# A change to a kernel

A Trainium2 kernel in raw Bass. Each change is traced through the code before it is run; then its result is given, and at the end why.

## The inputs

From the reference program:

~~~python
kernel_name = 'mk_gnn_resnorm_d2_gnn_r32_6c8cea'
~~~

The reference program's inputs, by name, type and shape:

~~~text
x: float32 [3125, 128]
src: int32 [103125]
dst: int32 [103125]
edge_attr_3: float32 [103125, 3]
edge_weight: float32 [103125]
L0_gnn_Wq: float32 [128, 128]
L0_gnn_bq: float32 [128]
L0_gnn_Wk: float32 [128, 128]
L0_gnn_bk: float32 [128]
L0_gnn_Wv: float32 [128, 128]
L0_gnn_bv: float32 [128]
L0_gnn_Wskip: float32 [128, 128]
L0_gnn_bskip: float32 [128]
L0_gnn_Wout: float32 [128, 128]
L0_gnn_bout: float32 [128]
L0_gnn_ln1_w: float32 [128]
L0_gnn_ln1_b: float32 [128]
L0_gnn_W1: float32 [512, 128]
L0_gnn_b1: float32 [512]
L0_gnn_W2: float32 [128, 512]
L0_gnn_b2: float32 [128]
L0_gnn_ln2_w: float32 [128]
L0_gnn_ln2_b: float32 [128]
L1_gnn_W_up0: float32 [32, 32]
L1_gnn_W_up1: float32 [32, 32]
L1_gnn_mlp_w0: float32 [8, 64]
L1_gnn_mlp_b0: float32 [64]
L1_gnn_mlp_w1: float32 [64, 64]
L1_gnn_mlp_b1: float32 [64]
L1_gnn_mlp_w2: float32 [64, 128]
L1_gnn_mlp_b2: float32 [128]
L1_gnn_W_out0: float32 [64, 32]
L1_gnn_W_out1: float32 [64, 32]
~~~

## The kernel

This version passes the check below. Parts that the changes do not touch are left out, as marked.

~~~python
from contextlib import ExitStack
import concourse.bass as bass
from concourse import mybir
import numpy as np
P = 128
F32 = mybir.dt.float32
BF16 = mybir.dt.bfloat16
I32 = mybir.dt.int32
U32 = mybir.dt.uint32
ALU = mybir.AluOpType
ACT = mybir.ActivationFunctionType
AX = mybir.AxisListType
ET = mybir.EngineType
N, E, D, H, C, HID = 3125, 103125, 128, 4, 32, 512
EPS = 1e-5
NB = 8
QT = 4
QC = QT * P
NQ = -(-E // (P * QT))
NT = NQ * QT
BQ = 8
BT = BQ * QT
STARTS = [*range(0, 193, BQ), 197]
STOPS = STARTS[1:] + [NQ]
BATCHES = len(STARTS)
# ... lines 26 to 32 stand in the diff
NW = NODE_TILES * P
TABLE_TILES = -(-N // P)
CT = 4
CW = CT * P
CUTS = [0, 1, 5, 9, 13, 17, 21, 24, 25]
NCH = len(CUTS) - 1
GE = NT * P // 16
EC = 256
EMB_STEPS = -(-GE // EC)
REAL = -(-E // P)
HS = BT + 1
BIG = 1e38
assert NQ % 2 == 0 and H * BT == P and NT * P >= E and 4 * NT <= NW
assert all(0 < e - s <= BQ for s, e in zip(STARTS, STOPS)) and QT * (NQ - 1) < REAL
K_ID, K_IOTA, K_NEGB, K_LN, K_EPS, K_NEGP = 0, 128, 256, 257, 258, 259
# ... lines 48 to 52 left out
def batch_of(q):
    return max(b for b in range(BATCHES) if STARTS[b] <= q)
def steps_at(q):
    for b in range(BATCHES):
# ... lines 57 to 71 left out
def weigh_slots():
    slots, slot = [], 0
    while len(slots) < NQ:
        for _ in range(2 if slot in DOUBLES or slot >= NQ else 1):
            j = len(slots)
            if j < NQ and slot >= STOPS[batch_of(j)] + CHAIN:
# ... lines 78 to 83 left out
LAST_SLOT = weigh_slot(NQ - 1) + 2
assert all(weigh_slot(STARTS[b - 1] - 1) <= STOPS[b] for b in range(2, BATCHES))
SUMS = 3
SKIPS = [*range(20, 34, 2)]
XROWS = [*range(36, 64, 2)]
def weighed(q):
    return [j for j in range(NQ) if weigh_slot(j) == q]
def added(q):
    return weighed(q - 1)
def build(nc, a, out):
    with ExitStack() as ctx:
        def sb(name, shape, dt=F32):
            return ctx.enter_context(nc.sbuf_tensor(name, shape, dt))
        def sem(name):
            return ctx.enter_context(nc.semaphore(name))
        def slot_sems(name, n):
            return [sem(f"{name}{i}") for i in range(n)]
        def dram(name, shape, dt=F32):
            return nc.dram_tensor(name, shape, dt, kind="Internal").ap()
        q_tab = dram("q_tab", [NW, D])
        kv_tab = dram("kv_tab", [TABLE_TILES * P, 2 * D])
# ... lines 105 to 111 stand in the diff
        wqkv = sb("wqkv", [P, 3 * D])
        bqkv = sb("bqkv", [P, 3 * D])
        xT = sb("xT", [P, NW])
        src_col = sb("src_col", [P, NT], I32)
        base_i = sb("base_i", [P, NT], I32)
        nrel = sb("nrel", [P, NT])
        yvec = sb("yvec", [P, NT * 3])
        acc = sb("acc", [P, 2, NW])
        rows = sb("rows", [P, RING * QT * 2 * D])
# ... lines 121 to 127 stand in the diff
        alpha = sb("alpha", [P, 2, P])
        scr = sb("scr", [P, P + 1])
        fw = sb("fw", [P, P])
        bw = sb("bw", [P, P])
        same = sb("same", [P, P + 1])
        masks = sb("masks", [P, P + 1])
        dst_lanes = sb("dst_lanes", [P, P + 2], I32)
        tile_max = sb("tile_max", [P, 2, H * HS])
        tile_sum = sb("tile_sum", [P, 2, H * HS])
        sum_fw = sb("sum_fw", [P, H * HS])
        sum_bw = sb("sum_bw", [P, H * HS + 2])
        row_fw = sb("row_fw", [P, H * HS])
        row_bw = sb("row_bw", [P, H * HS + 2])
        ends = sb("ends", [P, 2, 2, H * HS], I32)
# ... lines 142 to 155 left out
        ps = ctx.enter_context(nc.psum_tensor("ps", [P, 8, 512], F32))
        ident = consts[:, K_ID:K_ID + P]
        iota = consts[:, K_IOTA:K_IOTA + P]
        def vec(j, n=1):
            return vecs[:, j:j + n]
        def wt(off, n=P):
            return weights[:, off:off + n]
        accf = acc[:].rearrange("p m n -> p (m n)")
        emb = weights[:, 0:2 * EC].rearrange("p (b n) -> p b n", b=2)
        late = accf[:, 0:4 * NT]
        r_col, r_over, ysq0, ysq1 = [late[:, j * NT:(j + 1) * NT] for j in range(4)]
        dst_i = exb[:].rearrange("p a t f -> p (a t f)")[:, 0:NT].bitcast(I32)
        msgf = msg0[:].rearrange("p a t f -> p (a t f)")
        b2f = msgf[:, 0:3 * D].rearrange("p (k f) -> p k f", k=3)
        b2p = msgf[:, 3 * D:3 * D + 192].bitcast(BF16).rearrange("p (k f) -> p k f", k=3)
# ... lines 171 to 178 stand in the diff
        hot_of = hots[:].rearrange("p (s t e) -> p s t e", s=HOTS, t=QT)
        hiddens = hotf[:, 0:8 * QC].rearrange("p (b m n) -> p b m n", b=2, m=4)
        convs = hotf[:, 8 * QC:10 * QC].rearrange("p (b n) -> p b n", b=2)
        u1 = hotf[:, 10 * QC:12 * QC].rearrange("p (b t f) -> p b t f", b=2, f=D)
        u2 = hotf[:, 15 * QC:16 * QC].rearrange("p (t f) -> p t f", f=D)
        out2T = hotf[:, 12 * QC:14 * QC].rearrange("p (b n) -> p b n", b=2)
        zT = hotf[:, 14 * QC:15 * QC]
        xc = acc[:, 0, 0:TABLE_TILES * P].rearrange("p (t f) -> p t f", f=D)
        skipT = xT[:]
        wskip = wqkv[:, 0:D]
        z = xT[:, 0:TABLE_TILES * P].rearrange("p (t f) -> p t f", f=D)
# ... lines 190 to 192 left out
        resid = rowsf[:, 0:2 * QC].rearrange("p (b t f) -> p b t f", b=2, f=D)
# ... lines 194 to 201 left out
        upr = rowsf[:, 0:RING * QC].rearrange("p (s t f) -> p s t f", s=RING, t=QT)
        MA = hotf[:, 0:2 * QC].rearrange("p (b t f) -> p b t f", b=2, t=QT)
        MB = hotf[:, 2 * QC:4 * QC].rearrange("p (b t f) -> p b t f", b=2, t=QT)
        h1s = hotf[:, 4 * QC:6 * QC].rearrange("p (b n) -> p b n", b=2)
        h2s = hotf[:, 6 * QC:8 * QC].rearrange("p (b n) -> p b n", b=2)
        embb = hotf[:, 8 * QC:10 * QC].rearrange("p (b n) -> p b n", b=2)
        vy = hotf[:, 10 * QC:10 * QC + 2 * 384].rearrange("p (b t f) -> p b t f", b=2, t=QT)
        ub = hotf[:, 12 * QC:12 * QC + 256].rearrange("p (b t f) -> p b t f", b=2, t=QT)
        tb = hotf[:, 13 * QC:13 * QC + 512].rearrange("p (b t f) -> p b t f", b=4, t=QT)
        hot2 = hotT[:]
        ld = {k: sem("ld_" + k) for k in ("w", "graph", "const", "src", "r", "attr", "b2", "weights", "lanes", "ends", "dense")}
        far_in, emb_out = slot_sems("far_in", 2), slot_sems("emb_out", 2)
# ... lines 214 to 220 stand in the diff
        rows_in, q_in = slot_sems("rows_in", RING), slot_sems("q_in", 4)
        square_ready, hot_ready, squareT_ready, hotT_ready = sem("square_ready"), sem("hot_ready"), sem("squareT_ready"), sem("hotT_ready")
        qe_ready, prod_ready, score_ready = sem("qe_ready"), sem("prod_ready"), sem("score_ready")
        scr_mm, mask_ready, local_ready, ends_mm, ends_sb = (
            sem("scr_mm"), sem("mask_ready"), sem("local_ready"), sem("ends_mm"), sem("ends_sb"))
        row_ready, grown_ready, carry_sb, back_mm, back_sb, less_ready, carried_ready, ratio_ready = (
            sem("row_ready"), sem("grown_ready"), sem("carry_sb"), sem("back_mm"), sem("back_sb"), sem("less_ready"), sem("carried_ready"), sem("ratio_ready"))
        total_ready, shift_ready, ex_ready, probs_mm, skip_mm, skip_sb = (
            sem("total_ready"), sem("shift_ready"), sem("ex_ready"), sem("probs_mm"), sem("skip_mm"), sem("skip_sb"))
        msg_ready, sum_ready, acc_zero, acc_step = (
            sem("msg_ready"), sem("sum_ready"), sem("acc_zero"), sem("acc_step"))
        conv = sem("conv")
        prep_mm, prep_sb, xb_ready = sem("prep_mm"), sem("prep_sb"), sem("xb_ready")
        out1_mm, u1_sb, y_ready, turn1_mm, out2_sb, h_mm, h_sb, mlp_mm, u2_sb = (
            sem("out1_mm"), sem("u1_sb"), sem("y_ready"), sem("turn1_mm"), sem("out2_sb"), sem("h_mm"), sem("h_sb"), sem("mlp_mm"), sem("u2_sb"))
        za_ready, z_ready, turn2_mm, zT_sb, up_mm, up_sb, x_ready = (
            sem("za_ready"), sem("z_ready"), sem("turn2_mm"), sem("zT_sb"), sem("up_mm"), sem("up_sb"), sem("x_ready"))
        up_out = slot_sems("up_out", 2)
        stats = sem("stats")
# ... lines 240 to 242 left out
        h1_mm, h1_sb, h2_mm, h2_sb, w_mm = sem("h1_mm"), sem("h1_sb"), sem("h2_mm"), sem("h2_sb"), sem("w_mm")
        hot2_ready, u_ready, vy_ready, t1_ready, t2_ready, w_used, msgs_ready, g_used = (
            sem("hot2_ready"), sem("u_ready"), sem("vy_ready"), sem("t1_ready"), sem("t2_ready"), sem("w_used"), sem("msgs_ready"), sem("g_used"))
        sum2_ready, acc2_step, acc2_zero = sem("sum2_ready"), sem("acc2_step"), sem("acc2_zero")
        fin_mm, fin_sb, fin_ready, fin_out = sem("fin_mm"), sem("fin_sb"), sem("fin_ready"), sem("fin_out")
        pairs = [range(2 * g, min(2 * g + 2, TABLE_TILES)) for g in range(-(-TABLE_TILES // 2))]
        fours = [range(4 * g, min(4 * g + 4, NODE_TILES)) for g in range(-(-NODE_TILES // 4))]
        assert len(fours) == 7
        def chunk_tiles(j):
            return range(CUTS[j], CUTS[j + 1])
        def width(j):
            return len(chunk_tiles(j)) * P
        def node_cols(j):
            return slice(CUTS[j] * P, CUTS[j + 1] * P)
        def count(j):
            return len(chunk_tiles(j))
        def gathers_to(q):
            return 16 * sum(len(real_tiles(i)) for i in range(q % RING, q + 1, RING))
        def tile_cols(t):
            return slice(t * P, (t + 1) * P)
        def chain_bank(b):
            return (0, 3)[b % 2]
        def adds_before(j):
            return 1 + QT * j + len([s for s in STARTS[1:] if s < j])
        block = ctx.enter_context(nc.Block())
        @block.sync
        def _(sp):
            sp.dma_start(wqkv[:], a["wqkv"]).then_inc(ld["w"], 16)
            sp.dma_start(bqkv[:], a["bqkv"].partition_broadcast(P)).then_inc(ld["w"], 16)
            for j in range(4):
                cs = slice(j * NW // 4, (j + 1) * NW // 4)
                sp.dma_start(xT[:, cs], a["xT"][:, cs]).then_inc(ld_x[j], 16)
            sp.dma_start(dst_i, a["dst_col"]).then_inc(ld["graph"], 16)
            sp.dma_start(base_i[:], a["dst_first"].partition_broadcast(P)).then_inc(ld["graph"], 16)
            sp.dma_start(consts[:], a["consts"]).then_inc(ld["const"], 16)
            sp.dma_start(src_col[:], a["src_col"]).then_inc(ld["src"], 16)
            sp.dma_start(r_col, a["r_col"]).then_inc(ld["r"], 16)
            for g, tiles in enumerate(pairs):
                sp.wait_ge(kv_sb, g + 1)
                sp.dma_start(kv_tab[tiles[0] * P:(tiles[-1] + 1) * P, :].rearrange("(t p) f -> p t f", p=P),
                             kv_stage[:, g % 8, 0:len(tiles) * 2 * D].rearrange("p (t f) -> p t f", f=2 * D)).then_inc(kv_out[g % 8], 16)
            sp.dma_start(dst_rows, a["dst_rows"]).then_inc(ld["graph"], 16)
            sp.dma_start(first_rows, a["first_rows"]).then_inc(ld["graph"], 16)
            for g, tiles in enumerate(fours):
# ... lines 287 to 302 stand in the diff
                for k in range(QT):
                    sp.dma_start(qwin[:, q % 4, k, :], q_tab[bass.ds(base[k], P), :]).then_inc(q_in[q % 4], 16)
            def batch_rows(b):
                if b:
                    sp.wait_ge(mask_ready, 4 * b - 2)
                sp.dma_start(dst_lanes[:], a["dst_lanes"][b * P:(b + 1) * P, :]).then_inc(ld["lanes"], 16)
                sp.dma_start(ends[0:1].rearrange("p k a n -> p (k a n)"), a["tile_ends"][b:b + 1, :]).then_inc(ld["ends"], 16)
            def emb_cols(i):
                return i * EC, min(EC, GE - i * EC)
            def spread_lengths(i):
                at, n = emb_cols(i)
                if i >= 2:
                    sp.wait_ge(emb_out[i % 2], 16 * (i // 2))
                sp.dma_start(emb[:, i % 2, 0:n], r_far.rearrange("(g n) -> g n", g=16)[:, at:at + n].unsqueeze(1)
                             .to_broadcast([16, NB, n])).then_inc(far_in[i % 2], 16)
            def store_embedding(i):
                at, n = emb_cols(i)
                sp.wait_ge(emb_ready, i + 1)
                sp.dma_start(emb_rows.rearrange("k (g n) -> g k n", g=16)[:, :, at:at + n],
                             emb[:, i % 2, 0:n]).then_inc(emb_out[i % 2], 16)
            for q in range(NQ):
# ... lines 324 to 329 stand in the diff
                    sp.dma_start(r_far.rearrange("(p n) -> p n", p=P), r_col).then_inc(r_out, 16)
                if q == 5:
                    sp.wait_ge(r_out, 16)
                if emb_step(q, 6) is not None:
                    spread_lengths(emb_step(q, 6))
                if q == 14:
                    sp.dma_start(row_vecs[:].rearrange("p k f -> p (k f)"), a["row_vecs"].partition_broadcast(P)).then_inc(ld["dense"], 16)
                if q == 18:
                    sp.wait_ge(yprep, 12)
                    sp.dma_start(xc.rearrange("p t f -> p (t f)"), a["x_rows"]).then_inc(ld_x[0], 16)
                if q == 26:
                    sp.dma_start(xb[:].rearrange("p t f -> p (t f)"), a["x_rows"]).then_inc(ld_x[1], 16)
# ... lines 342 to 347 left out
                if q + 1 in STOPS[1:-1]:
                    batch_rows(STOPS.index(q + 1))
                if q == NQ - 8:
# ... lines 351 to 353 left out
            batch_rows(BATCHES - 1)
# ... lines 355 to 358 left out
            for n in range(NQ // 2):
                if n >= 2:
                    sp.wait_ge(h1_mm, n - 1)
                units = emb_rows[:, 2 * n * QC:(2 * n + 2) * QC].rearrange("k (q s c) -> k q s c", q=2, s=2)
# ... lines 363 to 365 left out
            for j in range(NCH):
                sp.wait_ge(fin_ready, j + 1)
                tiles = chunk_tiles(j)
                full = [t for t in tiles if (t + 1) * P <= N]
# ... lines 370 to 372 left out
                for t in tiles[len(full):]:
# ... lines 374 to 376 left out
        def _(pool):
# ... lines 378 to 380 left out
            for q in range(NQ):
# ... lines 382 to 385 left out
                for k in real_tiles(q):
                    t = q * QT + k
                    nc.gpsimd.indirect_dma_start(
                        kvr[:, q % RING, k, :], None, kv_tab,
                        bass.IndirectOffsetOnAxis(src_col[:, t:t + 1].bitcast(U32), 0)).then_inc(rows_in[q % RING], 16)
# ... lines 391 to 395 left out
            for q in range(NQ):
                if q >= RING:
                    pool.wait_ge(g_used, q - RING + 1)
                for k in real_tiles(q):
                    t = q * QT + k
                    nc.gpsimd.indirect_dma_start(
                        upr[:, q % RING, k, :], None, up_tab,
                        bass.IndirectOffsetOnAxis(src_col[:, t:t + 1].bitcast(U32), 0)).then_inc(rows_in[q % RING], 16)
        @block.tensor
        def _(pe):
            pe.wait_ge(ld["w"], 32)
            for g, tiles in enumerate(pairs):
                for j in range(4):
                    if tiles[0] == 0 or (tiles[0] * P <= j * NW // 4 < (tiles[-1] + 1) * P):
                        if j * NW // 4 < (tiles[-1] + 1) * P:
                            pe.wait_ge(ld_x[j], 16)
                if g >= 4:
                    pe.wait_ge(kv_sb, g - 3)
                for k, t in enumerate(tiles):
                    mm = pe.matmul(ps[:, g % 4, 2 * D * k:2 * D * (k + 1)], xT[:, tile_cols(t)], wqkv[:, D:3 * D], start=True, stop=True)
                mm.then_inc(kv_mm, 1)
            for g, tiles in enumerate(fours):
                if g >= 4:
                    pe.wait_ge(q_sb, g - 3)
                for k, t in enumerate(tiles):
                    mm = pe.matmul(ps[:, 4 + g % 4, D * k:D * (k + 1)], xT[:, tile_cols(t)], wqkv[:, 0:D], start=True, stop=True)
                mm.then_inc(q_mm, 1)
# ... lines 423 to 431 stand in the diff
                    mm = pe.matmul(ps[:, 1 + q % 2, k * P:(k + 1) * P], hotT[:, q % TURNS, k, :], qwin[:, q % 4, k, :], start=True, stop=True)
                mm.then_inc(qe_ready, 1)
            def sums(j):
                pe.wait_ge(msg_ready, j + 1)
                pe.wait_ge(hot_ready, j + 1)
                if j >= SUMS:
                    pe.wait_ge(acc_step, adds_before(j - SUMS + 1))
                for k in range(QT):
                    mm = pe.matmul(ps[:, 4 + j % SUMS, k * P:(k + 1) * P], msg0[:, j % 3, k, :], hot_of[:, j % HOTS, k, :], start=True, stop=True)
# ... lines 441 to 448 stand in the diff
                pe.wait_ge(ld["weights"], 16)
                pe.wait_ge(skip_sb, len(fours))
                pe.matmul(ps[:, 7, 0:P], centring[:], wt(W_UP), start=True, stop=True).then_inc(prep_mm, 1)
            one = ident[0:1, 0:1]
            def chain(b, step):
                bank = chain_bank(b)
                if step == 0:
                    pe.wait_ge(score_ready, STOPS[b])
                    if pads_to(b):
                        pe.wait_ge(pad_ready, pads_to(b))
                    if b >= 2:
                        pe.wait_ge(msg_ready, bank_free(b))
                    pe.transpose(ps[:, bank, 0:P], alpha[:, b % 2, :], ident).then_inc(scr_mm, 1)
                if step in (1, 4):
                    pe.wait_ge(local_ready, 4 * b + (2 if step == 1 else 4))
                    pe.transpose(ps[0:1, bank, P:2 * P], fw[:, P - 1:P], ident)
                    pe.transpose(ps[0:1, bank, 2 * P:3 * P], bw[:, 0:1], ident).then_inc(ends_mm, 1)
                if step in (2, 5):
                    pe.wait_ge(row_ready, 4 * b + (2 if step == 2 else 4))
                    if step == 5:
                        pe.wait_ge(ratio_ready, 3 * b + 3)
                    from_fw, from_bw = (row_fw, row_bw) if step == 2 else (sum_fw, sum_bw)
                    for h in range(H):
                        lanes = ps[BT * h:BT * (h + 1), bank, :]
                        pe.matmul(lanes[:, 3 * P:3 * P + 1], from_fw[0:1, HS * h:HS * h + BT], one, start=True, stop=True)
                        mm = pe.matmul(lanes[:, 3 * P + 1:3 * P + 2], from_bw[0:1, HS * h + 2:HS * h + 2 + BT], one, start=True, stop=True)
                        if step == 5:
                            mm = pe.matmul(lanes[:, 3 * P + 2:3 * P + 3], ratio[0:1, 1, h:h + 1].to_broadcast([1, C]), one, start=True, stop=True)
                    mm.then_inc(back_mm, 1)
# ... lines 478 to 487 stand in the diff
                    sums(j)
                for step in steps[1:]:
                    chain(b, step)
                if q in SKIPS:
                    skip(SKIPS.index(q))
                if q == NQ + 2:
                    prepare()
            pe.wait_ge(prep_sb, 1)
            pe.wait_ge(acc_step, adds_before(NQ))
            def first_out(j):
                pe.wait_ge(conv, j + 1)
                if j:
                    pe.wait_ge(u1_sb, j)
                for k, t in enumerate(chunk_tiles(j)):
                    to = ps[:, 2, k * P:(k + 1) * P]
                    mm = pe.matmul(to, convs[:, j % 2, k * P:(k + 1) * P], wt(W_OUT), start=True, stop=True)
                mm.then_inc(out1_mm, 1)
            def turn1(j):
# ... lines 506 to 508 left out
                for k in range(count(j)):
                    mm = pe.transpose(ps[:, 3, k * P:(k + 1) * P], u1[:, j % 2, k, :], ident)
# ... lines 511 to 517 left out
            def mlp(j, ks):
# ... lines 519 to 521 left out
                for k in ks:
                    to = ps[:, 6, k * P:(k + 1) * P]
                    for m in range(HID // P):
                        mm = pe.matmul(to, hiddens[:, j % 2, m, k * P:(k + 1) * P], wt(W_2 + m * P), start=(m == 0), stop=(m == HID // P - 1))
                if ks and ks[-1] == count(j) - 1:
                    mm.then_inc(mlp_mm, 1)
            def turn2(j):
# ... lines 529 to 531 left out
                for k, t in enumerate(chunk_tiles(j)):
                    mm = pe.transpose(ps[:, 1, k * P:(k + 1) * P], z[:, t, :], ident)
# ... lines 534 to 575 left out
            def edge_weights(q):
# ... lines 577 to 580 left out
                to = ps[:, 2 + q % 2, :].rearrange("p (s k f) -> p k s f", s=2, k=2)
                pe.matmul(ps[:, 2 + q % 2, :], ones3[0:3, :], b2rep[0:3].rearrange("p t f -> p (t f)"),
                          start=True, stop=False, skip_group_check=True)
                for k in range(2):
                    mm = pe.matmul(to[:, k], h2s[:, u, (2 * half + k) * P:(2 * half + k + 1) * P],
# ... lines 586 to 600 left out
            for n in range(NQ // 2):
                ahead = n + 1 < NQ // 2
# ... lines 603 to 611 left out
            sum_quad(NQ - 1)
            for j in range(NCH):
                if j == 0:
                    pe.wait_ge(acc2_step, QT * NQ + 1)
                if j >= 4:
                    pe.wait_ge(fin_sb, j - 3)
                for k, t in enumerate(chunk_tiles(j)):
                    to = ps[:, j % 4, k * P:(k + 1) * P]
                    pe.matmul(to, acc[:, 0, tile_cols(t)], wt(W_OA), start=True, stop=False)
                    mm = pe.matmul(to, acc[:, 1, tile_cols(t)], wt(W_OB), start=False, stop=True)
                mm.then_inc(fin_mm, 1)
        @block.scalar
        def _(act):
            def one_hots(q, to, squared, ready):
                for k in range(QT):
                    op = nc.scalar.activation(to[:, k, :], iota, ACT.Square, bias=nrel[:, q * QT + k:q * QT + k + 1])
                op.then_inc(square_ready, 1)
                act.wait_ge(square_ready, squared)
                nc.scalar.activation(to, to, ACT.Relu, bias=1.0, scale=-1.0).then_inc(ready, 1)
            def make_hots(q):
                if q >= HOTS:
# ... lines 633 to 643 stand in the diff
                act.wait_ge(skip_mm, i + 1)
                cols = slice(fours[i][0] * P, (fours[i][-1] + 1) * P)
                nc.scalar.activation(skipT[:, cols], ps[:, 7, 0:len(fours[i]) * P], ACT.Identity, bias=vec(V_BSKIP)).then_inc(skip_sb, 1)
            def prepare():
                act.wait_ge(ld["weights"], 16)
                last_of = wt(W_M2, 2 * P).rearrange("p (s f) -> p s f", s=2)[:, :, 96:128]
                nc.scalar.mul(last_of, last_of, 1.0 / np.sqrt(3).item()).then_inc(const_ready, 1)
                nc.scalar.mul(weights[:, W_OA:W_OB + D], weights[:, W_OA:W_OB + D], 1.0 / (8.0 * 16.0)).then_inc(const_ready, 1)
                act.wait_ge(qe_ready, NQ)
                act.wait_ge(prep_mm, 1)
                nc.scalar.copy(wup, ps[:, 7, 0:P]).then_inc(prep_sb, 1)
            def per_head(row):
                return row.rearrange("p (h t) -> p h t", h=H)
            def chain(b, step):
# ... lines 658 to 663 left out
                if step == 2:
# ... lines 665 to 667 left out
                    nc.scalar.activation(less[0:1, :], grown[0:1, 1, :], ACT.Exp, scale=-1.0 / np.sqrt(C).item()).then_inc(less_ready, 1)
                    nc.scalar.copy(per_head(tile_max[0:1, 0, :])[:, :, 0], per_head(row_fw[0:1, :])[:, :, BT]).then_inc(carry_sb, 1)
                if step == 3:
                    act.wait_ge(shift_ready, 2 * b + 1)
                    nc.scalar.activation(scr[:, 0:P], scr[:, 0:P], ACT.Exp, scale=1.0 / np.sqrt(C).item()).then_inc(ex_ready, 1)
# ... lines 673 to 680 left out
            act.wait_ge(rel_ready, 1)
            for q in range(-3, LAST_SLOT):
# ... lines 683 to 689 left out
                if q + 3 < NQ:
                    turned(q + 3)
                if q in SKIPS:
                    skipped(SKIPS.index(q))
# ... lines 694 to 696 left out
                if q == NQ + 2:
                    prepare()
                i = emb_step(q, 10)
                if i is not None:
                    act.wait_ge(far_in[i % 2], 16 * (i // 2 + 1))
                    nc.scalar.activation(emb[:, i % 2, :], emb[:, i % 2, :], ACT.Square, bias=consts[:, K_NEGB:K_NEGB + 1],
                                         scale=float(NB - 1)).then_inc(emb_sq, 1)
                i = emb_step(q, 11)
                if i is not None:
                    act.wait_ge(emb_sq, i + 1)
                    nc.scalar.activation(emb[:, i % 2, :], emb[:, i % 2, :], ACT.Exp, bias=consts[:, K_LN:K_LN + 1],
                                         scale=-0.5).then_inc(emb_ready, 1)
            act.wait_ge(ld["w"], 64)
            def root(n, j):
                act.wait_ge(moment[n], j + 1)
                nc.scalar.activation(rstd[:, n, j % 2, 0:count(j)], moments[:, n, j % 2, 0:count(j), 1], ACT.Sqrt,
                                     bias=consts[:, K_EPS:K_EPS + 1]).then_inc(std[n], 1)
            def normalise(n, j, to, ready):
                act.wait_ge(shift[n], j + 1)
                for k in range(count(j)):
                    op = nc.scalar.activation(to(k), to(k), ACT.Identity, bias=nshift[:, n, j % 2, k:k + 1], scale=rstd[:, n, j % 2, k:k + 1])
# ... lines 718 to 721 left out
            def second_input(j):
# ... lines 723 to 725 left out
                nc.scalar.activation(out2T[:, j % 2, 0:width(j)], ps[:, 3, 0:width(j)], ACT.Identity, bias=vec(V_L1B),
                                     scale=vec(V_L1W)).then_inc(out2_sb, 1)
            def relu(j, m):
# ... lines 729 to 732 left out
                nc.scalar.activation(hiddens[:, j % 2, m, 0:width(j)], ps[:, 4 + n % 2, 0:width(j)], ACT.Relu, bias=vec(V_B1 + m)).then_inc(h_sb, 1)
# ... lines 734 to 761 left out
            def silu1(n):
# ... lines 763 to 765 left out
                nc.scalar.activation(h1s[:, n % 2, :], ps[:, 0, :], ACT.Silu, bias=vec(V_MB0)).then_inc(h1_sb, 1)
            def silu2(n):
# ... lines 768 to 770 left out
                nc.scalar.activation(h2s[:, n % 2, :], ps[:, 1, :], ACT.Silu, bias=vec(V_MB1)).then_inc(h2_sb, 1)
# ... lines 772 to 774 left out
            for n in range(NQ // 2):
                for half, silu in enumerate((silu1, silu2)):
                    q = 2 * n + half
                    if n + 1 < NQ // 2:
# ... lines 779 to 781 left out
                    one_hots(q, hot2[:, q % 2], NQ + q + 1, hot2_ready)
            def final_root(j):
                act.wait_ge(moment[0], NCH + j + 1)
                nc.scalar.activation(fin_rstd[:, j, 0:count(j)], fin_moments[:, j, 0:count(j), 1], ACT.Sqrt,
                                     bias=consts[:, K_EPS:K_EPS + 1]).then_inc(std[0], 1)
            final_root(0)
            for j in range(NCH):
# ... lines 789 to 791 left out
                for k in range(count(j)):
                    op = nc.scalar.activation(last[:, CUTS[j] + k, :], last[:, CUTS[j] + k, :], ACT.Identity, bias=fin_shift[:, j, k:k + 1],
# ... lines 794 to 796 left out
        def _(dve):
            v = nc.vector
            yv = yvec[:].rearrange("p (t c) -> p t c", c=3)
            dve.wait_ge(ld["graph"], 32)
            v.tensor_tensor(nrel[:], base_i[:], dst_i, ALU.subtract).then_inc(rel_ready, 1)
# ... lines 802 to 810 left out
            for g, tiles in enumerate(pairs):
                n = len(tiles)
                dve.wait_ge(kv_mm, g + 1)
                if g >= 8:
                    dve.wait_ge(kv_out[g % 8], 16 * (g // 8))
                v.tensor_tensor(kv_stage[:, g % 8, 0:n * 2 * D].rearrange("p (t f) -> p t f", t=n),
                                ps[:, g % 4, 0:n * 2 * D].rearrange("p (t f) -> p t f", t=n),
                                bqkv[:, D:3 * D].unsqueeze(1).to_broadcast([P, n, 2 * D]), ALU.add).then_inc(kv_sb, 1)
            for g, tiles in enumerate(fours):
                n = len(tiles)
                dve.wait_ge(q_mm, g + 1)
                v.tensor_tensor(q_stage[:, g, 0:n * D].rearrange("p (t f) -> p t f", t=n),
# ... lines 823 to 830 stand in the diff
            dve.wait_ge(r_ready, 1)
            v.scalar_tensor_tensor(out=r_col, in0=r_col, scalar=0.0, in1=r_over, op0=ALU.max, op1=ALU.add).then_inc(r_ready, 1)
            def square_norms():
                dve.wait_ge(ld["attr"], 16)
                v.tensor_tensor(ysq0, yv[:, :, 0], yv[:, :, 0], ALU.mult).then_inc(yprep, 1)
                v.tensor_tensor(ysq1, yv[:, :, 1], yv[:, :, 1], ALU.mult).then_inc(yprep, 1)
                dve.wait_ge(yprep, 2)
                v.tensor_tensor(ysq0, ysq0, ysq1, ALU.add).then_inc(yprep, 1)
                dve.wait_ge(yprep, 3)
                v.tensor_tensor(ysq1, yv[:, :, 2], yv[:, :, 2], ALU.mult).then_inc(yprep, 1)
                dve.wait_ge(yprep, 4)
                v.tensor_tensor(ysq0, ysq0, ysq1, ALU.add).then_inc(yprep, 1)
            def directions(part):
                ts = slice(part * NT // 2, (part + 1) * NT // 2)
# ... lines 845 to 851 left out
                v.scalar_tensor_tensor(out=yv[:, ts, :], in0=yv[:, ts, :], scalar=np.sqrt(3).item(),
                                       in1=ysq1[:, ts].unsqueeze(2).to_broadcast([P, NT // 2, 3]), op0=ALU.mult, op1=ALU.mult).then_inc(yprep, 1)
            def biased_rows(i):
                to, row = (xc, row_bout) if i < len(fours) else (xb, row_l2b)
# ... lines 856 to 858 left out
                v.tensor_tensor(to[:, ts, :], to[:, ts, :], row.unsqueeze(1).to_broadcast([P, ts.stop - ts.start, D]), ALU.add).then_inc(xb_ready, 1)
            def bias_pieces():
                dve.wait_ge(ld["b2"], 16)
                v.tensor_scalar(b2f[0:1, 0, 96:128], b2f[0:1, 0, 96:128], 1.0 / np.sqrt(3).item(), None, ALU.mult).then_inc(bprep, 1)
                for k in range(3):
                    dve.wait_ge(bprep, 2 * k + 1)
                    v.tensor_copy(b2p[0:1, k, :], b2f[0:1, k, :]).then_inc(bprep, 1)
                    if k < 2:
                        dve.wait_ge(bprep, 2 * k + 2)
                        v.tensor_tensor(b2f[0:1, k + 1, :], b2f[0:1, k, :], b2p[0:1, k, :], ALU.subtract).then_inc(bprep, 1)
# ... lines 869 to 880 left out
            def scores(q):
# ... lines 882 to 886 left out
                to = alpha[:, b % 2, :].rearrange("p (h t) -> p t h", h=H)[:, lane:lane + QT, :]
                v.tensor_reduce(to, work[:, q % 2, :].rearrange("p (t h c) -> p t h c", t=QT, h=H), AX.X, ALU.add).then_inc(score_ready, 1)
            def weigh(j):
# ... lines 890 to 895 left out
                v.tensor_tensor(msg0[:, j % 3].rearrange("p t (h c) -> p t h c", h=H),
                                kvr[:, j % RING, :, D:2 * D].rearrange("p t (h c) -> p t h c", h=H),
                                p_of.unsqueeze(3).to_broadcast([P, QT, H, C]), ALU.mult).then_inc(msg_ready, 1)
            def shrink_first(j, base):
# ... lines 900 to 902 left out
                to = acc[:, 1, bass.ds(base[0], 1)]
                v.tensor_scalar(to, to, sum_states[:, b % 2, 2:3], None, ALU.mult).then_inc(acc_step, 1)
            def add_tile(j, k, base):
# ... lines 906 to 908 left out
                to = acc[:, 1, bass.ds(base[k], P)]
                v.tensor_tensor(to, to, ps[:, 4 + j % SUMS, k * P:(k + 1) * P], ALU.add).then_inc(acc_step, 1)
            def chain(b, step):
# ... lines 912 to 914 left out
                if step == 0:
# ... lines 916 to 919 left out
                    v.tensor_tensor(same[:], dst_lanes[:, 1:P + 2], dst_lanes[:, 0:P + 1], ALU.is_equal).then_inc(mask_ready, 1)
# ... lines 921 to 924 left out
                    v.tensor_scalar(masks[:], same[:], 0.5, 2 * BIG, ALU.subtract, ALU.mult).then_inc(mask_ready, 1)
                    dve.wait_ge(mask_ready, 4 * b + 2)
                    v.tensor_scalar(row_masks[0:1], row_same[0:1], 0.5, 2 * BIG, ALU.subtract, ALU.mult).then_inc(mask_ready, 1)
# ... lines 928 to 931 left out
                if step == 1:
# ... lines 933 to 940 left out
                    v.tensor_tensor(grown[0:1, 0, :], row_bw[0:1, 0:H * HS].rearrange("p (h t) -> p h t", h=H)[:, :, 1],
                                    tile_max[0:1, 0, :].rearrange("p (h t) -> p h t", h=H)[:, :, 0], ALU.subtract).then_inc(grown_ready, 1)
                    dve.wait_ge(grown_ready, 2 * b + 1)
                    v.tensor_scalar(grown[0:1, 1, :], grown[0:1, 0, :], 0.0, None, ALU.max).then_inc(grown_ready, 1)
                if step == 2:
# ... lines 946 to 952 left out
                    v.tensor_tensor(scr[:, 0:P], turned_scores, bw[:], ALU.subtract).then_inc(shift_ready, 1)
# ... lines 954 to 990 left out
            for q in range(LAST_SLOT):
# ... lines 992 to 995 left out
                for n in range(max(len(adding), len(weighing), 1)):
# ... lines 997 to 1004 left out
                    if n == 0 and q < NQ:
# ... lines 1006 to 1012 left out
                    if n == 0 and q < NQ:
# ... lines 1014 to 1026 left out
                if q == 34:
                    dve.wait_ge(ld["dense"], 16)
                    v.tensor_tensor(row_b2, row_b2, row_l1b, ALU.add).then_inc(row_sum, 1)
                if q in XROWS:
                    biased_rows(XROWS.index(q))
                if q == 10:
                    dve.wait_ge(b2_in, 48)
                    v.tensor_copy(b2rep[0:3], b2rows[0:3].unsqueeze(1).to_broadcast([3, QT, D])).then_inc(const_ready, 1)
# ... lines 1035 to 1038 left out
            dve.wait_ge(acc_step, adds_before(NQ))
            dve.wait_ge(ld["dense"], 16)
            dve.wait_ge(skip_sb, len(fours))
            def wide(row, j):
                return row.unsqueeze(1).to_broadcast([P, count(j), D])
# ... lines 1044 to 1074 left out
            def second_sum(j):
                dve.wait_ge(mlp_mm, j + 1)
                dve.wait_ge(res_ready, 2 * j + 2)
                v.tensor_tensor(u2[:, 0:count(j), :], bank(6, j), resid[:, j % 2, 0:count(j), :], ALU.add).then_inc(u2_sb, 1)
            def residual(j):
                to = resid[:, j % 2, 0:count(j), :]
                dve.wait_ge(y_ready, j + 1)
                v.tensor_tensor(to, u1[:, j % 2, 0:count(j), :], wide(row_l1w, j), ALU.mult).then_inc(res_ready, 1)
                dve.wait_ge(res_ready, 2 * j + 1)
                dve.wait_ge(row_sum, 1)
                v.tensor_tensor(to, to, wide(row_b2, j), ALU.add).then_inc(res_ready, 1)
            def centre(j):
# ... lines 1087 to 1089 left out
                for k in range(count(j)):
                    op = v.scalar_tensor_tensor(out=u2[:, k, :], in0=u2[:, k, :], scalar=moments[:, 1, j % 2, k, 0:1], in1=row_l2w,
                                                op0=ALU.subtract, op1=ALU.mult)
# ... lines 1093 to 1108 left out
            def up_rows(j):
# ... lines 1110 to 1113 left out
                v.tensor_tensor(exb[:, j % 2, 0:count(j), :], bank(7, j),
                                rstd[:, 2, j % 2, 0:count(j)].unsqueeze(2).to_broadcast([P, count(j), D]), ALU.mult).then_inc(up_sb, 1)
# ... lines 1116 to 1147 left out
            def add2(q, k, base):
# ... lines 1149 to 1152 left out
                to = acc[:, :, bass.ds(base[k], P)]
                v.tensor_tensor(to, to, ps[:, 4 + 2 * (q % 2) + k // 2, (k % 2) * 256:(k % 2) * 256 + 256]
                                .rearrange("p (m f) -> p m f", m=2), ALU.add).then_inc(acc2_step, 1)
            for q in range(NQ):
# ... lines 1157 to 1163 left out
                y = yvec[:, q * QT * 3:(q + 1) * QT * 3].rearrange("p (t c) -> p t c", c=3) \
                    .unsqueeze(3).to_broadcast([P, QT, 3, 32])
                vyb = vy[:, b].rearrange("p t (c m) -> p t c m", c=3)
                dve.wait_ge(rows_in[q % RING], gathers_to(NQ - 1 - (NQ - 1 - q % RING) % RING) + gathers_to(q))
# ... lines 1168 to 1181 left out
                v.tensor_tensor(MB[:, b, :, 32:128].rearrange("p t (c m) -> p t c m", c=3),
                                w[:, :, 64:96].unsqueeze(2).to_broadcast([P, QT, 3, 32]), vv, ALU.mult).then_inc(g_used, 1)
# ... lines 1184 to 1188 left out
                v.tensor_tensor(MA[:, b, :, 32:128].rearrange("p t (c m) -> p t c m", c=3),
                                ub[:, b].unsqueeze(2).to_broadcast([P, QT, 3, 32]), y, ALU.mult).then_inc(msgs_ready, 1)
                if q:
                    add2(q - 1, 3, base)
            base = bases(NQ - 1)
            for k in range(QT):
                add2(NQ - 1, k, base)
# ... lines 1196 to 1208 left out
            def final_scale(j):
                dve.wait_ge(std[0], NCH + j + 1)
                r = fin_rstd[:, j, 0:count(j)]
                v.reciprocal(r, r).then_inc(inv[0], 1)
                dve.wait_ge(inv[0], NCH + j + 1)
                v.scalar_tensor_tensor(out=fin_shift[:, j, 0:count(j)], in0=fin_moments[:, j, 0:count(j), 0], scalar=-1.0,
                                       in1=r, op0=ALU.mult, op1=ALU.mult).then_inc(shift[0], 1)
            for j in range(NCH + 1):
                if j < NCH:
                    final_sum(j)
                if j:
# ... lines 1220 to 1226 stand in the diff
def layout(x):
    f = {k: np.asarray(v) for k, v in x.items()}
    def l0(n):
        return f["L0_gnn_" + n]
    def l1(n):
        return f["L1_gnn_" + n]
    a = {}
    c = np.zeros((P, K_N), np.float32)
    c[:, K_ID:K_ID + P] = np.eye(P)
    c[:, K_IOTA:K_IOTA + P] = np.arange(P)[None]
    c[:, K_NEGB] = -(np.arange(P) % NB)
    c[:, K_LN] = 0.5 * np.log(NB)
    c[:, K_EPS] = EPS
    c[:, K_NEGP] = -np.arange(P)
    a["consts"] = c
    v = np.zeros((P, V_N), np.float32)
    for j, n in ((V_BSKIP, "bskip"), (V_BOUT, "bout"), (V_L1W, "ln1_w"), (V_L1B, "ln1_b"), (V_L2W, "ln2_w"), (V_L2B, "ln2_b"), (V_B2, "b2")):
        v[:, j] = l0(n)
    v[:, V_B1:V_B1 + 4] = l0("b1").reshape(4, P).T
# ... lines 1246 to 1249 left out
    w = np.zeros((P, W_N), np.float32)
# ... lines 1251 to 1253 left out
    w[:, W_2:W_2 + HID] = l0("W2").T.reshape(4, P, D).transpose(1, 0, 2).reshape(P, HID)
# ... lines 1255 to 1266 left out
    a["wqkv"] = np.concatenate([l0("Wq").T, l0("Wk").T, l0("Wv").T], 1)
    a["bqkv"] = np.concatenate([l0("bq"), l0("bk"), l0("bv")])
    a["xT"] = np.zeros((P, NW), np.float32)
    a["xT"][:, :N] = f["x"].T
    rows = np.zeros((TABLE_TILES * P, D), np.float32)
    rows[:N] = f["x"]
    a["x_rows"] = rows.reshape(TABLE_TILES, P, D).transpose(1, 0, 2).reshape(P, TABLE_TILES * P)
    a["row_vecs"] = np.concatenate([l0("ln2_w"), l0("ln2_b"), l0("b2"), l0("bout"), l0("ln1_w"), l0("ln1_b")])
    src = np.zeros(NT * P, np.int32)
    src[:E] = f["src"]
    dst = np.full(NT * P + 2, N, np.int32)
    dst[0] = -1
    dst[1:E + 1] = f["dst"]
    a["src_col"] = src.reshape(NT, P).T
# ... lines 1281 to 1288 stand in the diff
    for b, (start, stop) in enumerate(zip(STARTS, STOPS)):
        around[b] = dst[stop * QC]
        for t in range(QT * start, QT * stop):
            around[b, :, t - QT * start] = dst[t * P:t * P + P + 2]
        first, last = around[b, 0, :, 1], around[b, 0, :, P]
        before, after = around[b, 0, :, 0], around[b, 0, :, P + 1]
        for k, pair in enumerate(((last, before), (first, after))):
            for m, values in enumerate(pair):
                ends[b, k, m, :, 1:] = values
    a["dst_lanes"] = around.reshape(BATCHES * P, P + 2)
    a["tile_ends"] = ends.reshape(BATCHES, -1)
    r = np.zeros(NT * P, np.float32)
    r[:E] = f["edge_weight"]
    a["r_col"] = r.reshape(P, NT)
    e = np.zeros((NT * P, 3), np.float32)
    e[:E] = f["edge_attr_3"]
    a["attr_col"] = e.reshape(NT, P, 3).transpose(1, 0, 2).reshape(P, 3 * NT)
    a["mlp_b2"] = l1("mlp_b2").reshape(1, D)
    return {k: np.ascontiguousarray(t) for k, t in a.items()}
def kernel(**inputs):
# ... lines 1309 to 1319 left out
    return np.ascontiguousarray(r.results[0]["out_rows"])
~~~

## The check

Each version is built for the chip and then run in the instruction-level simulator with its race detector on. The run must end, and the outputs must be finite and agree with the reference within bounds. A version can fail by a data race, a semaphore race, a deadlock, NaN or inf, wrong values, a read of memory that it has not written, or a refusal by the build. The simulator fills memory that was never written with NaN and refuses most reads of bytes that still belong to an earlier tile.

## Change 1, to the kernel above

~~~diff
--- before.py
+++ after.py
@@ -26,7 +26,6 @@
 RING = 16
 HOTS = 4
 TURNS = 3
-RELS = 4
 CHAIN = 4
 LAG = BQ + CHAIN
 NODE_TILES = -(-(N + P) // P)
@@ -105,7 +104,6 @@
         up_tab = dram("up_tab", [TABLE_TILES * P, D])
         r_far = dram("r_far", [NT * P])
         emb_rows = dram("emb_rows", [NB, NT * P])
-        rel_far = dram("rel_far", [NT * P], BF16)
         consts = sb("consts", [P, K_N])
         vecs = sb("vecs", [P, V_N])
         weights = sb("weights", [P, W_N])
@@ -121,7 +119,8 @@
         hots = sb("hots", [P, HOTS * QC])
         qwin = sb("qwin", [P, 4, QT, D])
         hotT = sb("hotT", [P, TURNS, QT, P])
-        rel = sb("rel", [P, RELS, QC], BF16)
+        rel = sb("rel", [P, 2 * QC], BF16)
+        identb = sb("identb", [P, P], BF16)
         work = sb("work", [P, 2, QC])
         exb = sb("exb", [P, 2, QT, D])
         msg0 = sb("msg0", [P, 3, QT, D])
@@ -171,8 +170,7 @@
         b2rows = msgf[:, 3 * D + 192:3 * D + 256].bitcast(BF16)
         rowsf = rows[:]
         hotf = rowsf[:, RING * QC:RING * QC + 16 * QC]
-        dst_rows, first_rows = [yvec[:, k * NT:(k + 1) * NT].bitcast(I32) for k in range(2)]
-        rel_rows = yvec[:, 2 * NT:2 * NT + NT // 2].bitcast(BF16)
+        dst_rows, first_rows = [yvec[0:NQ // 2, k * 2 * QC:(k + 1) * 2 * QC].bitcast(I32) for k in range(2)]
         kvr = rowsf.rearrange("p (s t f) -> p s t f", s=RING, t=QT)
         kv_stage = rowsf[:, 0:8 * QC].rearrange("p (s f) -> p s f", s=8)
         q_stage = rowsf[:, 8 * QC:15 * QC].rearrange("p (s f) -> p s f", s=7)
@@ -214,7 +212,7 @@
         ld_x = slot_sems("ld_x", 4)
         rel_ready, r_ready, r_out, emb_sq, emb_ready, pad_ready = (
             sem("rel_ready"), sem("r_ready"), sem("r_out"), sem("emb_sq"), sem("emb_ready"), sem("pad_ready"))
-        rel_out, res_ready, row_sum = sem("rel_out"), sem("res_ready"), sem("row_sum")
+        rel_mm, identb_ready, res_ready, row_sum = sem("rel_mm"), sem("identb_ready"), sem("res_ready"), sem("row_sum")
         yprep, bprep, b2_in, const_ready, rows_ready = sem("yprep"), sem("bprep"), sem("b2_in"), sem("const_ready"), sem("rows_ready")
         kv_mm, kv_sb, kv_out, q_mm, q_sb, q_out = (
             sem("kv_mm"), sem("kv_sb"), slot_sems("kv_out", 8), sem("q_mm"), sem("q_sb"), sem("q_out"))
@@ -287,16 +285,12 @@
                 sp.wait_ge(q_sb, g + 1)
                 sp.dma_start(q_tab[tiles[0] * P:(tiles[-1] + 1) * P, :].rearrange("(t p) f -> p t f", p=P),
                              q_stage[:, g, 0:len(tiles) * D].rearrange("p (t f) -> p t f", f=D)).then_inc(q_out, 16)
-            sp.wait_ge(rel_ready, 2)
-            sp.dma_start(rel_far.rearrange("(p n) -> p n", p=P), rel_rows).then_inc(rel_out, 16)
             sp.wait_ge(q_out, 16 * len(fours))
-            sp.wait_ge(rel_out, 16)
             sp.dma_start(wskip, a["weights"][:, W_SKIP:W_SKIP + D]).then_inc(ld["w"], 16)
             sp.dma_start(vecs[:], a["vecs"]).then_inc(ld["w"], 16)
             def windows(q):
                 if q >= 4:
                     sp.wait_ge(qe_ready, q - 3)
-                sp.dma_start(rel[:, q % RELS, :], rel_far[q * QC:(q + 1) * QC].partition_broadcast(P)).then_inc(q_in[q % 4], 16)
                 _, base = nc.values_load_multi_w_load_instructions(
                     base_i[0:1, q * QT:(q + 1) * QT], engines=(ET.SP,), min_val=0, max_val=N,
                     skip_runtime_bounds_check_because="destinations are node numbers")
@@ -324,6 +318,7 @@
                 windows(q)
                 if q == 3:
                     batch_rows(0)
+                    sp.wait_ge(rel_ready, 2)
                     sp.dma_start(yvec[:], a["attr_col"]).then_inc(ld["attr"], 16)
                     sp.dma_start(b2f[0:1, 0, :], a["mlp_b2"]).then_inc(ld["b2"], 16)
                     sp.wait_ge(r_ready, 2)
@@ -423,9 +418,19 @@
             pe.wait_ge(ld["const"], 16)
             pe.wait_ge(kv_sb, len(pairs))
             pe.wait_ge(q_sb, len(fours))
+            def spread(q):
+                if q == 0:
+                    pe.wait_ge(rel_ready, 2)
+                    pe.wait_ge(identb_ready, 1)
+                else:
+                    pe.wait_ge(squareT_ready, q)
+                if q - 4 in SKIPS:
+                    pe.wait_ge(skip_sb, SKIPS.index(q - 4) + 1)
+                pe.matmul(ps[:, 7, :], identb[0:NQ // 2, q // 2:q // 2 + 1].to_broadcast([NQ // 2, P]),
+                          rel[0:NQ // 2, (q % 2) * QC:(q % 2 + 1) * QC], start=True, stop=True).then_inc(rel_mm, 1)
             def queries(q):
                 pe.wait_ge(hotT_ready, q + 1)
-                pe.wait_ge(q_in[q % 4], 16 * (QT + 1) * (q // 4 + 1))
+                pe.wait_ge(q_in[q % 4], 16 * QT * (q // 4 + 1))
                 if q >= 2:
                     pe.wait_ge(prod_ready, q - 1)
                 for k in range(QT):
@@ -441,8 +446,7 @@
                 mm.then_inc(sum_ready, 1)
             def skip(i):
                 pe.wait_ge(ld["w"], 64)
-                if i:
-                    pe.wait_ge(skip_sb, i)
+                pe.wait_ge(squareT_ready, SKIPS[i] + 4)
                 cols = slice(fours[i][0] * P, (fours[i][-1] + 1) * P)
                 pe.matmul(ps[:, 7, 0:len(fours[i]) * P], wskip, xT[:, cols], start=True, stop=True).then_inc(skip_mm, 1)
             def prepare():
@@ -478,10 +482,14 @@
                 if step == 6:
                     pe.wait_ge(shift_ready, 2 * b + 2)
                     pe.transpose(ps[:, bank, 0:P], scr[:, 0:P], ident).then_inc(probs_mm, 1)
+            for q in range(2):
+                spread(q)
             for q in range(-1, LAST_SLOT):
                 b, steps = steps_at(q)
                 if q + 1 < NQ:
                     queries(q + 1)
+                if q + 3 < NQ:
+                    spread(q + 3)
                 for step in steps[:1]:
                     chain(b, step)
                 for j in weighed(q):
@@ -633,11 +641,11 @@
                     act.wait_ge(sum_ready, q - HOTS + 1)
                 one_hots(q, hot_of[:, q % HOTS], q + 1, hot_ready)
             def turned(q):
-                act.wait_ge(q_in[q % 4], 16 * (QT + 1) * (q // 4 + 1))
                 if q >= TURNS:
                     act.wait_ge(qe_ready, q - TURNS + 1)
                 to = hotT[:, q % TURNS].rearrange("p t e -> p (t e)")
-                nc.scalar.activation(to, rel[:, q % RELS, :], ACT.Square, bias=consts[:, K_NEGP:K_NEGP + 1]).then_inc(squareT_ready, 1)
+                act.wait_ge(rel_mm, q + 1)
+                nc.scalar.activation(to, ps[:, 7, :], ACT.Square, bias=consts[:, K_NEGP:K_NEGP + 1]).then_inc(squareT_ready, 1)
                 act.wait_ge(squareT_ready, q + 1)
                 nc.scalar.activation(to, to, ACT.Relu, bias=1.0, scale=-1.0).then_inc(hotT_ready, 1)
             def skipped(i):
@@ -823,8 +831,9 @@
                                 ps[:, 4 + g % 4, 0:n * D].rearrange("p (t f) -> p t f", t=n),
                                 bqkv[:, 0:D].unsqueeze(1).to_broadcast([P, n, D]), ALU.add).then_inc(q_sb, 1)
             dve.wait_ge(ld["graph"], 64)
-            v.tensor_tensor(rel_rows, dst_rows, first_rows, ALU.subtract).then_inc(rel_ready, 1)
+            v.tensor_tensor(rel[0:NQ // 2, :], dst_rows, first_rows, ALU.subtract).then_inc(rel_ready, 1)
             dve.wait_ge(ld["const"], 16)
+            v.tensor_copy(identb[:], ident).then_inc(identb_ready, 1)
             v.tensor_scalar(centring[:], ident, 1.0 / D, 1.0 / np.sqrt(32).item(), ALU.subtract, ALU.mult).then_inc(const_ready, 1)
             dve.wait_ge(ld["r"], 16)
             v.tensor_scalar(r_over, r_col, 1.0, 1e4, ALU.is_gt, ALU.mult).then_inc(r_ready, 1)
@@ -1220,7 +1229,7 @@
                     final_scale(j - 1)
 _SHAPES = {
     "consts": (P, K_N), "vecs": (P, V_N), "weights": (P, W_N), "wqkv": (P, 3 * D), "bqkv": (3 * D,), "xT": (P, NW),
-    "src_col": (P, NT), "dst_col": (P, NT), "dst_first": (NT,), "dst_rows": (P, NT), "first_rows": (P, NT), "dst_lanes": (BATCHES * P, P + 2),
+    "src_col": (P, NT), "dst_col": (P, NT), "dst_first": (NT,), "dst_rows": (NQ // 2, 2 * QC), "first_rows": (NQ // 2, 2 * QC), "dst_lanes": (BATCHES * P, P + 2),
     "tile_ends": (BATCHES, 4 * H * HS), "r_col": (P, NT), "attr_col": (P, 3 * NT), "mlp_b2": (1, D),
     "x_rows": (P, TABLE_TILES * P), "row_vecs": (6 * D,),
 }
@@ -1281,8 +1290,8 @@
     tiles = dst[1:-1].reshape(NT, P)
     a["dst_col"] = tiles.T
     a["dst_first"] = tiles[:, 0]
-    a["dst_rows"] = tiles.reshape(P, NT)
-    a["first_rows"] = np.repeat(tiles[:, 0], P).reshape(P, NT)
+    a["dst_rows"] = tiles.reshape(NQ // 2, 2 * QC)
+    a["first_rows"] = np.repeat(tiles[:, 0], P).reshape(NQ // 2, 2 * QC)
     around = np.empty((BATCHES, H, BT, P + 2), np.int32)
     ends = np.empty((BATCHES, 2, 2, H, HS), np.int32)
     ends[:, :, 0, :, 0], ends[:, :, 1, :, 0] = -1, -2
~~~

### Trace

1. Hunks in order.
 - `RELS` is removed.
 - DRAM `rel_far` is removed.
 - `rel` becomes `[P, 2 * QC]` bf16 (2048 B per partition, was 4096). `identb` `[P, P]` bf16 is new (256 B).
 - `dst_rows`/`first_rows` become 101-partition views of `yvec`; `rel_rows` is removed.
 - Semaphore `rel_out` goes; `rel_mm` and `identb_ready` arrive.
 - SP loses the `rel_far` store, its two waits, and the broadcast load in `windows`; it gains `wait_ge(rel_ready, 2)` at q == 3.
 - PE gains `spread` (bank 7), has a new `q_in` count, a new wait in `skip`, and the calls of `spread`.
 - ACT `turned` reads PSUM bank 7.
 - DVE writes `rel` directly and copies `identb`.
 - Shapes and host layout follow.

2. Sizes. NQ = ceil(103125/512) = 202, NT = 808, NQ // 2 = 101, 2*QC = 1024. 101*1024 = 103424 = 808*128, so both host reshapes are exact. `yvec` has 2424 columns; the views take 0:1024 and 1024:2048 and do not overlap. SBUF use falls by 1792 B per partition. Closed.

3. Does the matmul produce the old broadcast? The old load took flat edges q*512 to q*512+511. The new row r holds flat 1024r onward, so quad q lies in row q // 2 at column (q % 2)*512. The stationary operand is column q // 2 of the identity, repeated 128 times, K = 101. Output [m, n] = rel[q // 2, (q % 2)*512 + n] on every partition. q = 0: row 0, columns 0:512; q = 101: row 50, columns 512:1024; q = 201: row 100, columns 512:1024. All are in range. The product is 1 times a bf16 value plus zeros, so it is exact in fp32. The other rows are finite, because DVE writes all of `rel[0:NQ // 2, :]`; rows 101 to 127 are never read. The values were already bf16 before. Closed.

4. Operand legality. The output `ps[:, 7, :]` is 512 fp32, exactly one bank. Both operands are bf16 in SBUF, starting at partition 0. The stationary operand has column step 0; the Trainium skill's TensorE page gives fast weight load a column step range of -1023 to 1024, and 0 is inside it. `ratio[...].to_broadcast([1, C])` is a stationary broadcast of the same form. ACT may read PSUM, and Square writes fp32 into SBUF `hotT`. DVE's subtract has two SBUF inputs starting in quadrant 0. Closed.

5. Who writes `rel` and `identb` before PE reads? DVE waits `ld["graph"], 64`, subtracts and raises `rel_ready` to 2, then waits `ld["const"], 16` and copies `ident` with `identb_ready`. `spread(0)` waits for both. Later spreads follow on the same queue. Neither buffer has another printed writer. Closed.

6. Is `yvec` overwritten too early? `attr_col` now lands over the two int views. `sp.wait_ge(rel_ready, 2)` stands immediately before it; that increment follows DVE's reads, which followed both loads in full. Closed.

7. What else leaned on the removed SP waits? `wskip` overwrites `wqkv[:, 0:D]`, read by the q matmuls. Those precede `q_mm`, `q_sb`, `q_out`, and `sp.wait_ge(q_out, 16 * len(fours))` remains. `vecs` has no earlier printed reader. Left-out lines could name `rel_out` or `RELS`; nothing printed does.

8. `q_in` counts. `windows` now issues QT = 4 DMAs of 16 each, 64 per use. PE waits 64 for q = 0, 128 for q = 4, 64*51 = 3264 for q = 200. Could a later use fill an earlier count? `windows(q)` waits `qe_ready, q - 3`, set by `queries(q - 4)` after its own full wait. The ACT wait is gone and needs none, since it no longer reads a target of the `q_in` DMAs. Closed.

9. Bank 7 before the loop. The q matmuls wrote bank 7 for g = 3, and DVE read it; `pe.wait_ge(q_sb, len(fours))` precedes `spread(0)`. `sums` uses 4 to 6, `queries` 1 and 2, `chain` 0 and 3.

10. Spread against turned. `spread(q)` waits `squareT_ready, q`, i.e. the Square of `turned(q - 1)` has completed its read. `turned(q)` waits `rel_mm, q + 1`. At q = 1 PE waits for 1, given by `turned(0)`; at q = 100, for 100; at q = 201, for 201. Only ACT raises `squareT_ready` and only PE raises `rel_mm`. No overlap in bank 7.

11. Spread against skip. At slot s in {20, ..., 32} PE issues `spread(s + 3)`, then `skip(i)`, then in slot s+1 `spread(s + 4)`. `skip(i)` waits `squareT_ready, s + 4`, so `turned(s + 3)` has read. For s = 20 that is 24 Squares, q = 0..23. `spread(24)` has q - 4 = 20 in SKIPS and waits `skip_sb, 1`. The last pair is s = 32: count 36, then `spread(36)` waits `skip_sb, 7`. The dropped wait on `skip_sb, i` is covered: before `skip(1)` at 22 comes `spread(24)`. ACT's order in slot 20 is `turned(23)`, then `skipped(0)`, which matches the PE order. Closed.

12. `prepare` at slot 204 writes bank 7. `queries(201)` in slot 200 waited `hotT_ready, 202`, whose Relu follows the last Square. `skip_sb` is waited for in full. Closed.

13. Start-up cycle? ACT slot -3: `turned(0)` needs `spread(0)`, which needs only preamble work. `spread(1)` needs Square 0. PE slot -1: `queries(0)` needs `hotT_ready, 1`, then `spread(2)` needs `turned(1)` from ACT slot -2. ACT slot -1 then runs `turned(2)`. ACT slot 0: `turned(3)` waits `qe_ready, 1`, already issued, and `spread(3)` in PE slot 0 waits 3 Squares. No cycle. `turned` and `spread` both cover 0..201.

14. Steady-state cycle? ACT slot q now waits for PE to reach `spread(q + 3)` in PE slot q; before, `qe_ready, q + 1` needed only the head of PE slot q - 1. So PE must finish the chain and sums of slot q - 1. Printed chain waits name DVE results (`score_ready`, `local_ready`, `row_ready`, `ratio_ready`), which need ACT chain work such as `ex_ready`. With the same slot schedule, that ACT work belongs to slots up to q - 1. Sums need `hot_ready`; the slot where `make_hots` runs is in left-out lines. `sums(j)` in PE slot q itself stands after `spread(q + 3)`, so `turned(q + 3)` by itself would not block hots made in slot q. Hots made one slot late would block, and no printed line shows that.

15. SP side of the same question. PE slot q needs `q_in` for q + 1, hence SP at slot q + 1. ACT slot q formerly waited `q_in` of q + 3, hence SP at slot q + 3. The new requirement on SP is the looser one, so stores waiting for `emb_ready` and loads waiting for `mask_ready` gain no cycle.

16. Constants on ACT. `turned` reads `K_NEGP`. PE waits `ld["const"], 16` before `spread(0)`, and ACT waits `rel_mm, 1`, which orders this read too.

17. Weighing. Values, shapes, counts and start-up all close. The riskiest new access is the shared use of bank 7 by `spread`, `turned`, `skip` and `skipped`; it is closed by `pe.wait_ge(squareT_ready, SKIPS[i] + 4)` and the `skip_sb` wait in `spread`. The residual risk is a slot cycle through the unseen ACT lines of step 14. The forecast is a pass.

Verdict before the run: it passes the check (chance of passing: 89 in 100).

### Result

The version passed the check. It also gave the right result on a Trainium2 chip.

## Why change 1 passed

A near version deadlocked:

~~~text
DeadlockException: Deadlock detected!
simulate(): machine quiescent with 10 timeline(s) still parked — deadlock:
  Core 0: PE waits for ACT, ACT waits for PE.
  Core 0: PE is stuck at I-12079 (Matmult, kernel.py:431): squareT_ready (Sem169) is 11 and must be >= 12. ACT I-20640 (Activation, kernel.py:650) would add 1, but comes 3 instructions after I-20636, where ACT is stuck; 190 more instructions would add to it.
  Core 0: ACT is stuck at I-20636 (EventSemaphore, just before kernel.py:673): ends_mm (Sem177) is 0 and must be >= 1. PE I-12091 (Matmult, kernel.py:471) would add 1, but comes 8 instructions after I-12079, where PE is stuck; 51 more instructions would add to it.
[cut]
~~~

From that version to this one:

~~~diff
--- before.py
+++ after.py
@@ -261,6 +261,4 @@
         def chain_bank(b):
             return (0, 3)[b % 2]
-        def skips_by(q):
-            return len([s for s in SKIPS if s <= q])
         def adds_before(j):
             return 1 + QT * j + len([s for s in STARTS[1:] if s < j])
@@ -427,6 +425,6 @@
                 else:
                     pe.wait_ge(squareT_ready, q)
-                if 0 < skips_by(q - 5) and q - 5 < NQ:
-                    pe.wait_ge(skip_sb, skips_by(q - 5))
+                if q - 4 in SKIPS:
+                    pe.wait_ge(skip_sb, SKIPS.index(q - 4) + 1)
                 pe.matmul(ps[:, 7, :], identb[0:NQ // 2, q // 2:q // 2 + 1].to_broadcast([NQ // 2, P]),
                           rel[0:NQ // 2, (q % 2) * QC:(q % 2 + 1) * QC], start=True, stop=True).then_inc(rel_mm, 1)
@@ -449,5 +447,5 @@
             def skip(i):
                 pe.wait_ge(ld["w"], 64)
-                pe.wait_ge(squareT_ready, SKIPS[i] + 5)
+                pe.wait_ge(squareT_ready, SKIPS[i] + 4)
                 cols = slice(fours[i][0] * P, (fours[i][-1] + 1) * P)
                 pe.matmul(ps[:, 7, 0:len(fours[i]) * P], wskip, xT[:, cols], start=True, stop=True).then_inc(skip_mm, 1)
@@ -485,12 +483,12 @@
                     pe.wait_ge(shift_ready, 2 * b + 2)
                     pe.transpose(ps[:, bank, 0:P], scr[:, 0:P], ident).then_inc(probs_mm, 1)
-            for q in range(3):
+            for q in range(2):
                 spread(q)
             for q in range(-1, LAST_SLOT):
                 b, steps = steps_at(q)
-                if q + 4 < NQ:
-                    spread(q + 4)
                 if q + 1 < NQ:
                     queries(q + 1)
+                if q + 3 < NQ:
+                    spread(q + 3)
                 for step in steps[:1]:
                     chain(b, step)
~~~

The easiest break is a circular wait between PE and ACT around bank 7. `spread(q)` waits `squareT_ready, q`, which ACT raises in `turned(q - 1)`.

In the near version PE slot q began with `spread(q + 4)`, so it needed `turned(q + 3)`, which ACT runs in that same slot q. By the slot arithmetic this is slot 8: `spread(12)` needs `squareT_ready` 12, and the count is 11. The message puts the ACT instruction that would add 1 (I-20640) three instructions after I-20636, where ACT is stuck on `ends_mm`. The PE matmult that raises `ends_mm` (I-12091) comes eight instructions after I-12079, where PE is stuck. ACT's chain work thus stands before `turned` in the slot, while PE's chain work stands after `spread`.

The line that keeps this version right is `spread(q + 3)`. In slot 8 it is `spread(11)` and needs 11 Squares, the last from `turned(10)` in ACT slot 7. `spread(12)` moves to slot 9, after the chain of slot 8. In return `turned(q + 3)` waits for `spread(q + 3)` in the same slot, but that spread needs ACT only up to slot q - 1.

The deciding rule comes from code and message: each queue issues in order, so a wait must not depend on work behind the other queue's matching wait.

The trace in hindsight. The forecast was right. Steps 10, 13 and 14 decide it: the counts of `squareT_ready` and `rel_mm`, the start-up slots, and the head of PE slot q needing ACT only up to slot q - 1. Step 14 treated ACT's chain and hot work partly by assumption, since part of the ACT loop body and most of its chain are left out, and step 17 kept that as its residual doubt; the pass settles it. Step 17 named the sharing of bank 7 with `skip` as the riskiest access, whereas the near run shows the distance between `spread` and the chain to be tighter. Step 7's doubt about unseen uses of `rel_out` or `RELS` is settled too.

To carry over. When a per-slot producer is added to one engine's queue ahead of its chain work, work out which slot of the other engine its wait needs. If it is the same slot, check whether that engine first waits for something the producer's queue issues later.
